# A change to a kernel

A Trainium2 kernel in Tile for eight cores. Each change is traced through the code before it is run; then its result is given, and at the end why.

## The inputs

From the reference program:

~~~python
kernel_name = 'mk_seq_preln_d1_jaxref_r4_3f6865'
~~~

The reference program's inputs, by name, type and shape, before any split over the cores:

~~~text
L0_attn_x: bfloat16 [8, 1024, 256]
L0_attn_Wq: bfloat16 [256, 256]
L0_attn_bq: bfloat16 [256]
L0_attn_Wk: bfloat16 [256, 256]
L0_attn_bk: bfloat16 [256]
L0_attn_Wv: bfloat16 [256, 256]
L0_attn_bv: bfloat16 [256]
L0_attn_Wo: bfloat16 [256, 256]
L0_attn_bo: bfloat16 [256]
L0_attn_dp_w1: bfloat16 [256, 128]
L0_attn_dp_b1: bfloat16 [128]
L0_attn_ln_g: bfloat16 [128]
L0_attn_ln_b: bfloat16 [128]
L0_attn_dp_w2: bfloat16 [128, 1]
L0_attn_dp_b2: bfloat16 [1]
L0_attn_g_w1: bfloat16 [1, 16]
L0_attn_g_b1: bfloat16 [16]
L0_attn_g_w2: bfloat16 [16, 1]
L0_attn_g_b2: bfloat16 [1]
L0_ffn_gate_w: bfloat16 [8, 256]
L0_ffn_gate_bias: bfloat16 [8]
L0_ffn_w1: bfloat16 [8, 128, 256]
L0_ffn_w2: bfloat16 [8, 256, 128]
L0_ffn_w3: bfloat16 [8, 128, 256]
L0_ffn_shared_gate_w: bfloat16 [256, 256]
L0_ffn_shared_up_w: bfloat16 [256, 256]
L0_ffn_shared_down_w: bfloat16 [256, 256]
~~~

## The kernel

This version passes the check below.

~~~python
import concourse.bass as bass
import concourse.tile as tile
from concourse import mybir
from concourse.kernels.custom_comms.mesh import tile_mesh_allgather_device
from concourse.masks import make_identity
BF = mybir.dt.bfloat16
HF = mybir.dt.float16
F32 = mybir.dt.float32
ACTF = mybir.ActivationFunctionType
ALU = mybir.AluOpType
AX = mybir.AxisListType
S = 1024
E = 256
NB = 8
H = 16
EPS = 1e-5
SHIFT = 24.0
RC_MIN = 1e-30
RC_MAX = 1e25
GROUPS = [list(range(8))]
def input_shard_spec():
    w = ("core_a", "core_b", "hbm")
    return {
        "L0_attn_x": (w, None, None),
        "L0_ffn_w1": (w, None, None),
        "L0_ffn_w2": (w, None, None),
        "L0_ffn_w3": (w, None, None),
        "L0_ffn_shared_gate_w": (w, None),
        "L0_ffn_shared_up_w": (w, None),
        "L0_ffn_shared_down_w": (w, None),
    }
CHUNKS = [(0, 2), (2, 2), (4, 2), (6, 1), (7, 1)]
LAG = 2
def kernel(tc, ins, outs):
    nc = tc.nc
    out = outs[0]
    a = {k[len("L0_attn_"):]: v[:] for k, v in ins.items() if k.startswith("L0_attn_")}
    f = {k[len("L0_ffn_"):]: v[:] for k, v in ins.items() if k.startswith("L0_ffn_")}
    V, G, A, T = nc.vector, nc.gpsimd, nc.scalar, nc.tensor
    with (
        tc.sbuf_pool(name="const", bufs=1) as cp,
        tc.sbuf_pool(name="big", bufs=1) as bp,
        tc.sbuf_pool(name="work", bufs=2) as wp,
        tc.sbuf_pool(name="pp", bufs=18) as ppool,
        tc.tile_pool(name="dr", bufs=2, space=bass.MemoryType.DRAM) as drp,
        tc.psum_pool(name="ps_s", bufs=2) as ps_s,
        tc.psum_pool(name="ps_o", bufs=1) as ps_o,
        tc.psum_pool(name="ps_f", bufs=2) as ps_f,
        tc.psum_pool(name="ps_a", bufs=1) as ps_a,
    ):
        def pf(shape, dt=F32):
            return ps_f.tile(shape, dt, name="pf", tag="pf")
        def pa(shape, dt=F32):
            return ps_a.tile(shape, dt, name="pa", tag="pa")
        x_sb = bp.tile([128, NB, E], BF, name="x_sb")
        xr = a["x"][0].rearrange("(b p) e -> p b e", p=128)
        def load(eng, name, shape, src):
            t = cp.tile(shape, BF, name=name)
            eng.dma_start(out=t[:], in_=src)
            return t
        def bcast(eng, name, n, src):
            t = cp.tile([128, n], BF, name=name)
            eng.dma_start(out=t[:], in_=src.partition_broadcast(128))
            return t
        SY, AC = nc.sync, nc.scalar
        SY.dma_start(out=x_sb[:, 0:2, :], in_=xr[:, 0:2, :])
        wk = load(AC, "wk", [128, 2, E], a["Wk"].rearrange("(k p) d -> p k d", p=128))
        bk = load(SY, "bk", [128, 2], a["bk"].rearrange("(c p) -> p c", p=128))
        wq = load(SY, "wq", [128, 2, E], a["Wq"].rearrange("(k p) d -> p k d", p=128))
        AC.dma_start(out=x_sb[:, 2:8, :], in_=xr[:, 2:8, :])
        bq = load(SY, "bq", [128, 2], a["bq"].rearrange("(c p) -> p c", p=128))
        wvh = cp.tile([128, 2, 384], BF, name="wvh")
        AC.dma_start(out=wvh[:, :, 256:384], in_=a["dp_w1"].rearrange("(k p) d -> p k d", p=128))
        SY.dma_start(out=wvh[:, :, 0:256], in_=a["Wv"].rearrange("(k p) d -> p k d", p=128))
        bvh = cp.tile([128, 384], BF, name="bvh")
        AC.dma_start(out=bvh[:, 256:384], in_=a["dp_b1"].partition_broadcast(128))
        SY.dma_start(out=bvh[:, 0:256], in_=a["bv"].partition_broadcast(128))
        w1n = load(SY, "w1n", [128, E], f["w1"][0])
        w3n = load(SY, "w3n", [128, E], f["w3"][0])
        w2n = load(SY, "w2n", [128, 2, 128], f["w2"][0].rearrange("(j p) f -> p j f", p=128))
        shn = cp.tile([96, E], BF, name="shn")
        for i, n_ in enumerate(("shared_gate_w", "shared_up_w", "shared_down_w")):
            SY.dma_start(out=shn[32 * i:32 * i + 32, :], in_=f[n_])
        gv = cp.tile([128, 3], BF, name="gv")
        SY.dma_start(out=gv[:, 0:1], in_=a["ln_g"].rearrange("(p o) -> p o", o=1))
        SY.dma_start(out=gv[:, 1:2], in_=a["ln_b"].rearrange("(p o) -> p o", o=1))
        SY.dma_start(out=gv[:, 2:3], in_=a["dp_w2"])
        dpb2 = bcast(SY, "dpb2", 1, a["dp_b2"])
        gw1 = bcast(SY, "gw1", 16, a["g_w1"].rearrange("o h -> (o h)"))
        gb1 = bcast(SY, "gb1", 16, a["g_b1"])
        gw2 = bcast(SY, "gw2", 16, a["g_w2"].rearrange("h o -> (h o)"))
        gb2 = bcast(SY, "gb2", 1, a["g_b2"])
        wo = load(SY, "wo", [128, 2, E], a["Wo"].rearrange("(k p) d -> p k d", p=128))
        bo = load(SY, "bo", [1, E], a["bo"].rearrange("(o e) -> o e", o=1))
        gbias = bcast(SY, "gbias", 8, f["gate_bias"])
        gwn = load(SY, "gwn", [8, E], f["gate_w"])
        mhalf = cp.tile([128, 8], F32, name="mhalf")
        ident = cp.tile([128, 128], BF, name="ident")
        identh = cp.tile([128, 128], HF, name="identh")
        nshift = cp.tile([128, 1], F32, name="nshift")
        hm8 = cp.tile([128, 8], HF, name="hm8")
        hm = cp.tile([128, 8, 256], HF, name="hm")
        ones = cp.tile([1, 128], BF, name="ones")
        bkf = cp.tile([128, 2], F32, name="bkf")
        gvf = cp.tile([128, 2], F32, name="gvf")
        def consts():
            G.memset(mhalf[:], -0.5)
            G.memset(nshift[:], -SHIFT)
            G.memset(ones[:], 1.0)
            G.memset(hm8[:], 1.0)
            G.affine_select(out=hm8[:], in_=hm8[:], pattern=[[-16, 8]], compare_op=ALU.is_ge, fill=0.0, base=0, channel_multiplier=1)
            G.affine_select(out=hm8[:], in_=hm8[:], pattern=[[16, 8]], compare_op=ALU.is_ge, fill=0.0, base=15, channel_multiplier=-1)
            make_identity(nc, ident[:])
            V.tensor_copy(identh[:], ident[:])
        def rstd_of(var, n, name):
            r = wp.tile([128, n], F32, name=name, bufs=4)
            ve = wp.tile([128, n], F32, name=name + "e")
            V.tensor_scalar(ve[:], var, EPS, None, ALU.add)
            G.tensor_tensor(r[:], ve[:], mhalf[:, 0:n], ALU.pow)
            return r
        xnT = bp.tile([128, 2, S], HF, name="xnT")
        kT = bp.tile([128, 2, S], HF, name="kT")
        qm = [bp.tile([128, 8, S], HF, name=f"qm{c}") for c in range(2)]
        def ln_stats(u0, nu):
            nb = 2 * nu
            mv = wp.tile([128, nb, 2], F32, name=f"mv{nu}", bufs=4)
            sts = []
            for bi in range(nb):
                st = wp.tile([128, 6], F32, name="st", bufs=6)
                V.bn_stats(out=st[:], in_=x_sb[:, 2 * u0 + bi, :])
                sts.append(st)
            for bi in range(nb):
                V.bn_aggr(out=mv[:, bi, :], in_=sts[bi][:])
            return mv, rstd_of(mv[:, :, 1], nb, f"rs{nu}")
        def ln_norm(u, mv, rs, i0):
            xn = wp.tile([128, 2, E], HF, name="xn", bufs=3)
            for bi in range(2):
                i = i0 + bi
                V.tensor_scalar(xn[:, bi, :], x_sb[:, 2 * u + bi, :], mv[:, i, 0:1], rs[:, i:i + 1], ALU.subtract, ALU.mult)
            pt = pf([128, 2, 256], HF)
            for j in range(2):
                for bi in range(2):
                    T.transpose(pt[:, j, bi * 128:(bi + 1) * 128], xn[:, bi, j * 128:(j + 1) * 128], identh[:])
            return pt
        def ln_evict(u, pt, on_act):
            dst = xnT[:, :, u * 256:(u + 1) * 256]
            if on_act:
                A.copy(dst, pt[:])
            else:
                V.tensor_copy(dst, pt[:])
        def qk_mm(u, w):
            p = pf([128, 2, 256], F32)
            for c in range(2):
                for k in range(2):
                    T.matmul(p[:, c, :], w[:, k, c * 128:(c + 1) * 128], xnT[:, k, u * 256:(u + 1) * 256], start=(k == 0), stop=(k == 1))
            return p
        def k_evict(u, p):
            for c in range(2):
                A.activation(kT[:, c, u * 256:(u + 1) * 256], p[:, c, :], ACTF.Identity, bias=bkf[:, c:c + 1])
        def q_evict(u, p):
            q = wp.tile([128, 2, 256], HF, name="q", bufs=3)
            V.tensor_tensor(q[:], p[:], bq[:, :, None].to_broadcast([128, 2, 256]), ALU.add)
            return q
        def q_mask(u, q, c, eng):
            eng.tensor_tensor(qm[c][:, :, u * 256:(u + 1) * 256], q[:, c, None, :].to_broadcast([128, 8, 256]), hm[:], ALU.mult)
        vp = bp.tile([128, NB, H, 17], HF, name="vp")
        gate = bp.tile([128, NB], F32, name="gate")
        hv = bp.tile([128, NB, 384], HF, name="hv")
        mvh = bp.tile([128, NB, 2], F32, name="mvh")
        def vh_block(b):
            p = pf([128, 384], F32)
            for k in range(2):
                T.matmul(p[:], xnT[:, k, b * 128:(b + 1) * 128], wvh[:, k, :], start=(k == 0), stop=(k == 1))
            V.tensor_tensor(hv[:, b, :], p[:], bvh[:], ALU.add)
        def h_stats(b):
            st = wp.tile([128, 6], F32, name="sth", bufs=4)
            V.bn_stats(out=st[:], in_=hv[:, b, 256:384])
            V.bn_aggr(out=mvh[:, b, :], in_=st[:])
        def gate_a():
            return rstd_of(mvh[:, :, 1], 8, "rh")
        def gate_b(r):
            V.tensor_copy(gvf[:], gv[:, 0:2])
            pt = pa([128, NB, 128], HF)
            for b in range(NB):
                hn = wp.tile([128, 128], HF, name="hn", bufs=3)
                V.tensor_scalar(hn[:], hv[:, b, 256:384], mvh[:, b, 0:1], r[:, b:b + 1], ALU.subtract, ALU.mult)
                T.transpose(pt[:, b, :], hn[:], identh[:])
            hg = wp.tile([128, NB, 128], HF, name="hg", bufs=1)
            A.activation(hg[:], pt[:], ACTF.Gelu, scale=gvf[:, 0:1], bias=gvf[:, 1:2])
            return hg
        def gate_c(hg):
            pd = pa([128, NB], F32)
            for b in range(NB):
                T.matmul(pd[:, b:b + 1], hg[:, b, :], gv[:, 2:3], start=True, stop=True)
            dr = wp.tile([128, NB], F32, name="dr", bufs=1)
            V.tensor_scalar(dr[:], pd[:], dpb2[:, 0:1], None, ALU.add)
            g1 = wp.tile([128, NB, 16], F32, name="g1", bufs=1)
            V.tensor_tensor(g1[:], dr[:, :, None].to_broadcast([128, NB, 16]), gw1[:, None, :].to_broadcast([128, NB, 16]), ALU.mult)
            V.tensor_tensor(g1[:], g1[:], gb1[:, None, :].to_broadcast([128, NB, 16]), ALU.add)
            g2 = wp.tile([128, NB, 16], F32, name="g2", bufs=1)
            A.activation(g2[:], g1[:], ACTF.Gelu)
            V.tensor_tensor(g2[:], g2[:], gw2[:, None, :].to_broadcast([128, NB, 16]), ALU.mult)
            g3 = wp.tile([128, NB], F32, name="g3", bufs=1)
            V.tensor_reduce(g3[:], g2[:], AX.X, ALU.add)
            V.tensor_scalar(g3[:], g3[:], gb2[:, 0:1], None, ALU.add)
            A.activation(gate[:], g3[:], ACTF.Tanh)
            for b in range(NB):
                V.tensor_scalar(vp[:, b, :, 0:16], hv[:, b, 0:256].rearrange("p (h d) -> p h d", d=16), gate[:, b:b + 1], None, ALU.mult)
        wmine = bp.tile([128, 960], BF, name="wmine")
        wall = bp.tile([128, 8, 960], BF, name="wall")
        gwT = bp.tile([128, 2, 8], BF, name="gwT")
        thr8 = cp.tile([128, 8, 8], F32, name="thr8")
        sel = cp.tile([8, 8, 128], HF, name="sel")
        def late_consts():
            G.memset(thr8[:], 0.0)
            G.affine_select(out=thr8[:], in_=thr8[:], pattern=[[-1, 8], [1, 8]], compare_op=ALU.is_ge, fill=-1e-37, base=0, channel_multiplier=0)
            G.memset(sel[:], 1.0)
            G.affine_select(out=sel[:], in_=sel[:], pattern=[[-1, 8], [0, 128]], compare_op=ALU.is_equal, fill=0.0, base=0, channel_multiplier=1)
        wsh = bp.tile([128, 2, 2, 256], BF, name="wsh")
        def weight_prep():
            p = pa([128, 960], BF)
            for i, s_ in enumerate([w1n[:, 0:128], w1n[:, 128:256], w3n[:, 0:128], w3n[:, 128:256], w2n[:, 0, :], w2n[:, 1, :]]):
                T.transpose(p[:, i * 128:(i + 1) * 128], s_, ident[:])
            for j in range(2):
                T.transpose(p[:, 768 + j * 96:768 + (j + 1) * 96], shn[:, j * 128:(j + 1) * 128], ident[0:96, 0:96])
            return p
        def weight_send():
            tile_mesh_allgather_device(tc, wall[:], wmine[:], "R p f -> S p R f", replica_groups=GROUPS)
        def weight_tail():
            for j in range(2):
                for i in range(2):
                    o = 768 + j * 96 + i * 32
                    V.tensor_copy(wsh[:, i, j, :].rearrange("p (r f) -> p r f", f=32), wall[:, :, o:o + 32])
            p2 = pa([128, 2, 8], BF)
            for j in range(2):
                T.transpose(p2[:, j, :], gwn[:, j * 128:(j + 1) * 128], ident[0:8, 0:8])
            V.tensor_copy(gwT[:], p2[:])
        def up_w(e, which, j):
            if e < 8:
                o = which * 256 + j * 128
                return wall[:, e, o:o + 128]
            k = e - 8
            return wsh[:, which, j, k * 128:(k + 1) * 128]
        def down_w(e):
            if e < 8:
                return wall[:, e, 512:768]
            o = 768 + (e - 8) * 96 + 64
            return wall[:, :, o:o + 32]
        x2 = bp.tile([128, NB, E], F32, name="x2")
        oT = bp.tile([128, 2, S], HF, name="oT")
        fin = bp.tile([128, NB, E], BF, name="fin")
        def tiles_of(ci):
            qb0, nqb = CHUNKS[ci]
            for c in range(2):
                kbs = list(range(qb0 + nqb))
                if nqb == 1:
                    kbs = [qb0] + kbs[:-1]
                for kb in kbs:
                    skip = max(0, kb - qb0)
                    w = (nqb - skip) * 128
                    per = 1024 // w
                    for h0 in range(0, 8, per):
                        yield (ci, c, kb, skip, w, list(range(h0, h0 + per)))
        def qk_exp(t):
            ci, c, kb, skip, w, hs = t
            qb0, nqb = CHUNKS[ci]
            qs = (qb0 + skip) * 128
            n = len(hs)
            s = ps_s.tile([128, n, w], F32, name="s", tag="s")
            per = 512 // w
            for h0 in range(0, n, per):
                T.matmul(s[:, h0:h0 + per, :], kT[:, c, kb * 128:(kb + 1) * 128],
                         qm[c][:, hs[h0]:hs[h0] + per, qs:qs + w], start=True, stop=True)
            p = ppool.tile([128, n, w], BF, name="p", tag="p")
            A.activation(p[:], s[:], ACTF.Exp, bias=nshift[:], scale=0.25)
            if kb >= qb0:
                G.affine_select(out=p[:, :, 0:128], in_=p[:, :, 0:128], pattern=[[0, n], [1, 128]],
                                compare_op=ALU.is_ge, fill=0.0, base=0, channel_multiplier=-1)
            return p
        rcall = bp.tile([128, NB, H], F32, name="rcall")
        def normalise(ci, c, ob):
            qb0, nqb = CHUNKS[ci]
            rc = rcall[:, qb0:qb0 + nqb, c * 8:(c + 1) * 8]
            V.reciprocal(rc, ob[:, :, :, 16])
            on = wp.tile([128, nqb, 8, 16], HF, name="on")
            V.tensor_tensor(on[:], ob[:, :, :, 0:16], rc[:, :, :, None].to_broadcast([128, nqb, 8, 16]), ALU.mult)
            pt = pa([128, nqb * 128], HF)
            for qb in range(nqb):
                T.transpose(pt[:, qb * 128:(qb + 1) * 128], on[:, qb].rearrange("p h d -> p (h d)"), identh[:])
            V.tensor_copy(oT[:, c, qb0 * 128:(qb0 + nqb) * 128], pt[:])
        obs = {}
        def pv(t, p):
            ci, c, kb, skip, w, hs = t
            qb0, nqb = CHUNKS[ci]
            first = (ci, c) not in obs
            if first:
                obs[(ci, c)] = ps_o.tile([128, nqb, 8, 17], F32, name="ob", tag="ob")
            ob = obs[(ci, c)]
            for hi, h in enumerate(hs):
                for qi in range(nqb - skip):
                    qb = qi + skip
                    T.matmul(ob[:, qb, h, :], p[:, hi, qi * 128:(qi + 1) * 128], vp[:, kb, c * 8 + h, :],
                             start=first, stop=(kb == (qb0 - 1 if nqb == 1 else qb0 + qb)), skip_group_check=True)
                    first = False
            if kb == (qb0 - 1 if nqb == 1 else qb0 + nqb - 1) and hs[-1] == 7:
                normalise(ci, c, ob)
                return c == 1
            return False
        def post(ci):
            qb0, nqb = CHUNKS[ci]
            n = nqb * 128
            tail = ci == len(CHUNKS) - 1
            mv = wp.tile([128, nqb, 2], F32, name="mv2")
            for qb in range(nqb):
                b = qb0 + qb
                p = pf([128, E], F32) if tail else pa([128, E], F32)
                T.matmul(p[:], ones[:], bo[:], start=True, stop=False)
                for c in range(2):
                    T.matmul(p[:], oT[:, c, b * 128:(b + 1) * 128], wo[:, c, :], start=False, stop=(c == 1))
                V.tensor_tensor(x2[:, b, :], p[:], x_sb[:, b, :], ALU.add)
                st = wp.tile([128, 6], F32, name="st2", bufs=4)
                V.bn_stats(out=st[:], in_=x2[:, b, :])
                V.bn_aggr(out=mv[:, qb, :], in_=st[:])
                yield
            rs = rstd_of(mv[:, :, 1], nqb, "rs2")
            yn = wp.tile([128, nqb, E], HF, name="yn")
            for qb in range(nqb):
                V.tensor_scalar(yn[:, qb, :], x2[:, qb0 + qb, :], mv[:, qb, 0:1], rs[:, qb:qb + 1], ALU.subtract, ALU.mult)
            pt = pa([128, 2, n], HF)
            for j in range(2):
                for qb in range(nqb):
                    T.transpose(pt[:, j, qb * 128:(qb + 1) * 128], yn[:, qb, j * 128:(j + 1) * 128], identh[:])
            yT = wp.tile([128, 2, n], HF, name="yT")
            V.tensor_copy(yT[:], pt[:])
            yield
            pl = pa([128, nqb, 8], F32)
            for qb in range(nqb):
                for j in range(2):
                    T.matmul(pl[:, qb, :], yT[:, j, qb * 128:(qb + 1) * 128], gwT[:, j, :], start=(j == 0), stop=(j == 1))
            sg = wp.tile([128, nqb, 8], F32, name="sg")
            A.activation(sg[:], pl[:], ACTF.Tanh, scale=0.5)
            V.tensor_scalar(sg[:], sg[:], 0.5, 0.5, ALU.mult, ALU.add)
            sc = wp.tile([128, nqb, 8], F32, name="sc")
            V.tensor_tensor(sc[:], sg[:], gbias[:, None, :].to_broadcast([128, nqb, 8]), ALU.add)
            sc4 = sc[:].rearrange("p b (g k) -> p b g k", k=2)
            gs = wp.tile([128, nqb, 4], F32, name="gs")
            V.tensor_tensor(gs[:], sc4[:, :, :, 0], sc4[:, :, :, 1], ALU.add)
            def rank(v, m, nm):
                d = wp.tile([128, nqb, m, m], F32, name=nm + "d")
                V.tensor_tensor(d[:], v[:, :, None, :].to_broadcast([128, nqb, m, m]), v[:, :, :, None].to_broadcast([128, nqb, m, m]), ALU.subtract)
                V.tensor_tensor(d[:], d[:], thr8[:, None, 0:m, 0:m].to_broadcast([128, nqb, m, m]), ALU.is_gt)
                r = wp.tile([128, nqb, m], F32, name=nm + "r")
                V.tensor_reduce(r[:], d[:], AX.X, ALU.add)
                return r
            gr = rank(gs[:], 4, "gr")
            yield
            tmp = wp.tile([128, nqb, 4, 2], F32, name="tmpv")
            V.scalar_tensor_tensor(tmp[:], gr[:, :, :, None].to_broadcast([128, nqb, 4, 2]), 1.5, sc4, ALU.is_lt, ALU.mult)
            er = rank(tmp[:].rearrange("p b g k -> p b (g k)"), 8, "er")
            yield
            ws = wp.tile([128, nqb, 8], F32, name="ws")
            V.scalar_tensor_tensor(ws[:], er[:], 1.5, sg[:], ALU.is_lt, ALU.mult)
            den = wp.tile([128, nqb], F32, name="den")
            V.tensor_reduce(den[:], ws[:], AX.X, ALU.add)
            V.tensor_scalar(den[:], den[:], 1e-20, None, ALU.add)
            V.reciprocal(den[:], den[:])
            ew = wp.tile([128, nqb, 8], HF, name="ew")
            V.scalar_tensor_tensor(ew[:], ws[:], 1.25, den[:, :, None].to_broadcast([128, nqb, 8]), ALU.mult, ALU.mult)
            pe = pa([8, n], HF)
            for qb in range(nqb):
                T.transpose(pe[:, qb * 128:(qb + 1) * 128], ew[:, qb, :], identh[:])
            ewT = wp.tile([8, n], HF, name="ewT")
            V.tensor_copy(ewT[:], pe[:])
            if nqb == 1 and not tail:
                ewb = wp.tile([128, 8, n], HF, name="ewb")
                for h in range(2):
                    eb = pa([128, 4, n], F32)
                    for ee in range(4):
                        T.matmul(eb[:, ee, :], sel[:, 4 * h + ee, :], ewT[:], start=True, stop=True)
                    V.tensor_copy(ewb[:, 4 * h:4 * h + 4, :], eb[:])
            elif not tail:
                ewd = drp.tile([8, n], HF, name="ewd")
                SY.dma_start(out=ewd[:], in_=ewT[:])
                ewb = wp.tile([128, 8, n], HF, name="ewb")
                SY.dma_start(out=ewb[:], in_=ewd[:].rearrange("e t -> (e t)").partition_broadcast(128).rearrange("p (e t) -> p e t", e=8))
            yield
            u = wp.tile([128, 10, n], BF, name="u")
            if tail:
                groups = [(8, 2), (0, 4), (4, 4)]
            else:
                g = 256 // n
                groups = [(e0, g) for e0 in [8, 9][::g] + list(range(0, 8, g))]
            for e0, g in groups:
                if tail:
                    pp_ = ps_s.tile([128, 2, g, n], F32, name="s", tag="s")
                else:
                    pp_ = pf([128, 2, g, n], F32)
                for ee in range(g):
                    for which in range(2):
                        for j in range(2):
                            T.matmul(pp_[:, which, ee, :], up_w(e0 + ee, which, j), yT[:, j, :], start=(j == 0), stop=(j == 1))
                th = wp.tile([128, g, n], HF, name="tht" if tail else "th", tag="tht" if tail else "th", bufs=2 if tail else 3)
                A.activation(th[:], pp_[:, 0], ACTF.Tanh, scale=0.5)
                v1 = wp.tile([128, g, n], F32, name="v1t" if tail else "v1", tag="v1t" if tail else "v1", bufs=2 if tail else 4)
                V.scalar_tensor_tensor(v1[:], th[:], 1.0, pp_[:, 0], ALU.add, ALU.mult)
                if e0 >= 8:
                    V.scalar_tensor_tensor(u[:, e0:e0 + g, :], v1[:], 0.5, pp_[:, 1], ALU.mult, ALU.mult)
                else:
                    V.tensor_tensor(v1[:], v1[:], pp_[:, 1], ALU.mult)
                    if tail:
                        eb = pf([128, g, n], F32)
                        for ee in range(g):
                            T.matmul(eb[:, ee, :], sel[:, e0 + ee, :], ewT[:], start=True, stop=True)
                        V.tensor_tensor(u[:, e0:e0 + g, :], v1[:], eb[:], ALU.mult)
                    else:
                        G.tensor_tensor(u[:, e0:e0 + g, :], v1[:], ewb[:, e0:e0 + g, :], ALU.mult)
                yield
            py = pa([128, nqb, E], F32) if tail else pf([128, nqb, E], F32)
            for qb in range(nqb):
                for k in [8, 9] + list(range(8)):
                    T.matmul(py[:, qb, :], u[:, k, qb * 128:(qb + 1) * 128], down_w(k), start=(k == 8), stop=(k == 7))
            V.tensor_tensor(fin[:, qb0:qb0 + nqb, :], py[:], x2[:, qb0:qb0 + nqb, :], ALU.add)
            yield
            every = wp.tile([128, 8, nqb * E], BF, name="every", bufs=2)
            mine = fin[:, qb0:qb0 + nqb, :].rearrange("p b e -> p (b e)")
            tile_mesh_allgather_device(tc, every[:], mine, "R p f -> S p R f", replica_groups=GROUPS)
            for qb in range(nqb):
                t0 = (qb0 + qb) * 128
                SY.dma_start(out=out[:, t0:t0 + 128, :].rearrange("r p e -> p r e"),
                             in_=every[:, :, qb * E:(qb + 1) * E])
            yield
        V.tensor_copy(bkf[:], bk[:])
        PRO = {mybir.EngineType.DVE, mybir.EngineType.Pool, mybir.EngineType.Activation, mybir.EngineType.PE}
        aux = []
        pend = []
        def pull(k):
            while k > 0 and aux:
                try:
                    next(aux[0])
                    k -= 1
                except StopIteration:
                    aux.pop(0)
        def flush(limit):
            while len(pend) > limit:
                t, p = pend.pop(0)
                if pv(t, p):
                    aux.append(post(t[0]))
        early = [t for ci in range(2) for t in tiles_of(ci)][:18]
        def ex(k=1):
            for _ in range(k):
                if early:
                    t = early.pop(0)
                    pend.append((t, qk_exp(t)))
        with tc.manual_schedule(engines=PRO):
            consts()
            mv0, rs0 = ln_stats(0, 1)
            V.tensor_copy(bkf[:], bk[:])
            pt0 = ln_norm(0, mv0, rs0, 0)
            V.tensor_copy(hm[:], hm8[:, :, None].to_broadcast([128, 8, 256]))
            ln_evict(0, pt0, True)
            mvs = {1: ln_stats(1, 1)}
            pq = qk_mm(0, wq)
            q = q_evict(0, pq)
            pk = qk_mm(0, wk)
            k_evict(0, pk)
            q_mask(0, q, 0, V)
            pt1 = ln_norm(1, *mvs[1], 0)
            ex(2)
            q_mask(0, q, 1, V)
            G.memset(vp[:, :, :, 16:17], 1.0)
            ln_evict(1, pt1, False)
            late_consts()
            wp_ = weight_prep()
            ex(1)
            pq = qk_mm(1, wq)
            q = q_evict(1, pq)
            pk = qk_mm(1, wk)
            k_evict(1, pk)
            ex(1)
            A.copy(wmine[:], wp_[:])
            q_mask(1, q, 0, V)
            mvs[2] = ln_stats(2, 1)
            ex(1)
            q_mask(1, q, 1, V)
            mvs[3] = ln_stats(3, 1)
            pt2 = ln_norm(2, *mvs[2], 0)
            ex(1)
            pt3 = ln_norm(3, *mvs[3], 0)
            ln_evict(2, pt2, False)
            ex(1)
            ln_evict(3, pt3, False)
            pq = qk_mm(2, wq)
            q2 = q_evict(2, pq)
            q_mask(2, q2, 1, G)
            pq = qk_mm(3, wq)
            ex(1)
            q3 = q_evict(3, pq)
            q_mask(3, q3, 1, G)
            for b in range(NB):
                vh_block(b)
                if b > 0:
                    h_stats(b - 1)
                if b % 4 != 3:
                    ex(1)
            h_stats(NB - 1)
            r = gate_a()
            weight_send()
            q_mask(2, q2, 0, V)
            pk = qk_mm(2, wk)
            k_evict(2, pk)
            ex(2)
            hg = gate_b(r)
            pk = qk_mm(3, wk)
            k_evict(3, pk)
            q_mask(3, q3, 0, V)
            gate_c(hg)
            weight_tail()
            while early:
                ex(1)
        steps = [2 + 5 + 10 + 4, 21, 21, 14]
        for ci in range(1, len(CHUNKS)):
            ts = list(tiles_of(ci))
            if ci == 1:
                ts = ts[12:]
                while len(pend) > 6:
                    flush(len(pend) - 1)
                    pull(1)
            rate = steps[ci - 1] / max(len(ts) - 5, 2)
            acc = 0.0
            for t in ts:
                pend.append((t, qk_exp(t)))
                flush(LAG)
                acc += rate
                pull(int(acc))
                acc -= int(acc)
        flush(0)
        flag = bp.tile([128, 1], F32, name="flag")
        flags = bp.tile([128, 8, 1], F32, name="flags")
        onec = bp.tile([128, 1], F32, name="onec")
        nok = bp.tile([1, 1], mybir.dt.int32, name="nok")
        def check_rows():
            g = wp.tile([128, NB * H], F32, name="gchk", bufs=1)
            rcf = rcall[:].rearrange("p b h -> p (b h)")
            V.tensor_scalar(g[:], rcf, RC_MIN, None, ALU.is_ge)
            V.scalar_tensor_tensor(g[:], rcf, RC_MAX, g[:], ALU.is_le, ALU.mult)
            V.tensor_reduce(flag[:], g[:], AX.X, ALU.min)
            G.memset(onec[:], 1.0)
            tile_mesh_allgather_device(tc, flags[:], flag[:], "R p f -> S p R f", replica_groups=GROUPS)
        def count_rows():
            pc = ps_o.tile([1, 8], F32, name="ob", tag="ob")
            T.matmul(pc[:], onec[:], flags[:].rearrange("p r f -> p (r f)"), start=True, stop=True)
            nf = wp.tile([1, 1], F32, name="nf", bufs=1)
            V.tensor_reduce(nf[:], pc[:], AX.X, ALU.add)
            V.tensor_copy(nok[:], nf[:])
        check_rows()
        pull(10 ** 6)
        count_rows()
        loads, vals = nc.values_load_multi_w_load_instructions(
            nok[0:1, 0:1], skip_runtime_bounds_check_because="only compared with a constant, never used as an offset")
        for ld in loads:
            tc.keep_in_program_order(ld)
        with tc.If(vals[0] < 1024):
            dm = wp.tile([128, 128], F32, name="dm", bufs=1)
            G.memset(dm[:], 0.0)
            G.affine_select(out=dm[:], in_=dm[:], pattern=[[-1, 128]], compare_op=ALU.is_ge, fill=-1e30, base=0, channel_multiplier=1)
            for ci, (qb0, nqb) in enumerate(CHUNKS):
                for c in range(2):
                    ob = ps_o.tile([128, nqb, 8, 17], F32, name="ob", tag="ob")
                    first = True
                    for qi in range(nqb):
                        qb = qb0 + qi
                        kk = (qb + 1) * 128
                        for h in range(8):
                            sq = ps_s.tile([128, 1024], F32, name="s", tag="s")
                            for k0 in range(0, kk, 512):
                                k1 = min(k0 + 512, kk)
                                T.matmul(sq[:, k0:k1], qm[c][:, h, qb * 128:kk], kT[:, c, k0:k1], start=True, stop=True)
                            V.tensor_tensor(sq[:, qb * 128:kk], sq[:, qb * 128:kk], dm[:], ALU.add)
                            mx = wp.tile([128, 1], F32, name="mx", bufs=4)
                            V.tensor_reduce(mx[:], sq[:, 0:kk], AX.X, ALU.max)
                            V.tensor_scalar(mx[:], mx[:], -0.25, None, ALU.mult)
                            p = ppool.tile([128, 1024], BF, name="p", tag="p")
                            A.activation(p[:, 0:kk], sq[:, 0:kk], ACTF.Exp, bias=mx[:], scale=0.25)
                            ptp = pf([128, NB, 128], BF)
                            for kb in range(qb + 1):
                                T.transpose(ptp[:, kb, :], p[:, kb * 128:(kb + 1) * 128], ident[:])
                            pts = ppool.tile([128, NB, 128], BF, name="p", tag="p")
                            V.tensor_copy(pts[:, 0:qb + 1, :], ptp[:, 0:qb + 1, :])
                            for kb in range(qb + 1):
                                T.matmul(ob[:, qi, h, :], pts[:, kb, :], vp[:, kb, c * 8 + h, :],
                                         start=first, stop=(kb == qb), skip_group_check=True)
                                first = False
                    normalise(ci, c, ob)
                for _ in post(ci):
                    pass
~~~

## The check

Each version is built for the chip and then run in the instruction-level simulator with its race detector on. The run must end, and the outputs must be finite and agree with the reference within bounds. A version can fail by a data race, a semaphore race, a deadlock, NaN or inf, wrong values, a read of memory that it has not written, or a refusal by the build. The simulator fills memory that was never written with NaN and refuses most reads of bytes that still belong to an earlier tile. Tile gives a tile its slot at its first write; tiles of one tag take their slots in the order in which the code first writes them, while other ready work may be reordered; a deadlock over slots is found when the kernel is built. The race detector takes semaphore waits and drains, with what follows from them, as order. Queue order serves between TensorE's matmuls and transposes, except in the row-tile case below; on another engine it does not order a compute instruction's write after an earlier compute instruction's read, whatever the distance. It also counts as data races, when nothing orders them, two engines on one PSUM bank and 32-partition quadrant, reads included; two matmuls from different row tiles of one tiling mode into one bank and quadrant; and two Pool instructions in which different Q7 cores both read or both write the same 16 partitions, the cores being counted from each operand's start partition. A wait on an engine's compute instruction covers its earlier compute instructions. Most reads of SBUF or PSUM bytes last written under another tensor's name are refused, padding included.

## Change 1, to the kernel above

~~~diff
--- before.py
+++ after.py
@@ -14,7 +14,7 @@
 NB = 8
 H = 16
 EPS = 1e-5
-SHIFT = 24.0
+SHIFT = 300.0
 RC_MIN = 1e-30
 RC_MAX = 1e25
 GROUPS = [list(range(8))]
~~~

### Trace

1. The diff has one hunk: `SHIFT = 24.0` becomes `SHIFT = 300.0`. The only reader is `G.memset(nshift[:], -SHIFT)`, and `nshift` is read only as the bias of the Exp in `qk_exp`. No tag, shape, slot, bank, semaphore or index changes.

2. Is -300 legal as an operand? `nshift` is `[128, 1]` F32 in SBUF, written by Pool in `consts()` before any `ex()`. The Trainium skill's ScalarE page allows a per-partition pointer bias and computes `func(scale * in + bias)` in fp32. The instruction stream is the same, so no new order, slot or space question arises in the main path. Closed.

3. What does Exp give now? The line is `A.activation(p[:], s[:], ACTF.Exp, bias=nshift[:], scale=0.25)`, so p = exp(0.25·s − 300). The smallest fp32 subnormal is about e^-103, so p is nonzero only if 0.25·s exceeds about 197.
 The old window of the guard shows the scale. With SHIFT 24, `RC_MIN = 1e-30` means sums up to 1e30, that is 0.25·s up to about 93; anything higher was left to the fallback. x is layer-normed before Wq and Wk, and a head has 16 dims, so scores near 200 after the 0.25 are not to be expected. The inputs themselves are not printed. Hence every p is 0.0, bf16 included.

4. First trip of `pv`: ci=0, c=0, kb=0. The weights `p[:, hi, ...]` are zeros and `vp[:, 0, h, :]` is finite, with its column 16 set to 1.0. The first matmul has start=True and the rest accumulate, so each of the 2·8·17 columns of `ob` is 0. The middle trip (ci=1, c=1) and the last (ci=4, nqb=1, kb=6 last) end the same way: denominator `ob[:, :, :, 16]` = 0.

5. `normalise`: `V.reciprocal(rc, ob[:, :, :, 16])` takes 1/0, which is inf in `rcall`. Next, `V.tensor_tensor(on[:], ob[:, :, :, 0:16], rc..., ALU.mult)` is 0·inf = NaN. `on` is transposed on the PE, copied to `oT`, multiplied by `wo`, and added into `x2`; NaN enters `bn_stats`, the router, `fin` and the gathers. There is no clamp between the reciprocal and the product.

6. Does the guard catch it? In `check_rows`, inf ≥ 1e-30 gives 1 and inf ≤ 1e25 gives 0, so `g` is 0 and the min is 0. `flags` is all-gathered, the ones matmul gives 0 per rank, and `nok` = 0. `vals[0] < 1024` is true on every core alike, so the eight cores agree to enter the branch and its gathers match.

7. Would the branch repair the output? For qb=0, h=0: kk=128, one matmul into `sq[:, 0:128]`, `dm` added on the diagonal block, row max scaled by -0.25, Exp with `bias=mx[:]`. The largest term is 1, so the denominator is at least about 1. For qb=7: kk=1024, two matmuls of 512 columns, one bank each. `ptp` is 8·128·2 = 2048 bytes, one bank. `ob` for nqb=2 is 2·8·17·4 = 1088 bytes, one bank, cleared by its first matmul alone. `SHIFT` is not used, and `oT`, `x2`, `fin` and `out` are rewritten by `normalise` and `post(ci)`. Arithmetic closes: final values should be finite and right if this branch is reached.

8. Is the branch reached without a failure? `check_rows()` comes after `flush(0)`, so all normalises, and `post` work pulled from `aux`, are issued first. `pull(10 ** 6)` completes the posts before the `If`. So inf and NaN are made and consumed by many instructions, and NaN is even stored to `out`, before the fallback begins. The check names NaN or inf as a failure of its own, and the simulator uses NaN as its mark for unwritten memory. Whether it stops at a computed inf or only examines the final output is not shown in the printed lines; that is the remaining doubt.

9. Correction to step 7's reach: the branch ran on no ordinary input whose rows stay in the window, so its race order is now exercised too. Tile places its waits as elsewhere, and `sq` is written by PE then DVE then read by ACT on tracked tiles. No fault found there.

10. Ranking: the zero denominator is met first, at ci=0's `normalise`, on every schedule, giving inf and then NaN well before the guard. The alternative is a pass by the fallback, should intermediate NaN be tolerated. The forecast is NaN or inf on the way.

Verdict before the run: it produces NaN or inf (chance of passing: 36 in 100).

### Result

The version produced NaN or inf.

~~~text
concourse.bass_interp.WorkerFailure: Worker process crashed during simulation: 1 (exit code 1), 2 (exit code 1), 3 (exit code 1), 4 (exit code 1), 5 (exit code 1), 6 (exit code 1), 7 (exit code 1), 8 (exit code 1)
Worker 1 raised bass_rust.NonfiniteError: rcall_195 has 32768 nonfinite elements, 100%
(The other workers' errors are in this exception's `raised`, and on stderr.)
~~~

## Trying a fix

Step 5 found it: `rcall_195` is the infinite reciprocal. Its 32768 elements, 100%, match the broadcast `rc` read by `normalise`, 128·2·8·16. This repair floors the zero denominator at 1e-30: 1e30 is finite, yet above `RC_MAX`, so the fallback still runs with `SHIFT` at 300.

~~~diff
--- before.py
+++ after.py
@@ -282,5 +282,6 @@
             qb0, nqb = CHUNKS[ci]
             rc = rcall[:, qb0:qb0 + nqb, c * 8:(c + 1) * 8]
-            V.reciprocal(rc, ob[:, :, :, 16])
+            V.tensor_scalar(rc, ob[:, :, :, 16], 1e-30, None, ALU.max)
+            V.reciprocal(rc, rc)
             on = wp.tile([128, nqb, 8, 16], HF, name="on")
             V.tensor_tensor(on[:], ob[:, :, :, 0:16], rc[:, :, :, None].to_broadcast([128, nqb, 8, 16]), ALU.mult)
~~~

The zero numerators times 1e30 stay zero, so the first pass is finite. Its `g` is 0, `nok` is 0 and every core takes the branch, whose row maximum gives denominators near 1 or more and rewrites the output. The floor adds no tile. The remaining risk is the branch, never run before: its races, its gathers inside the `If`, or its numbers may hide a second fault. A pass is more likely than not. Chance of passing: 72 in 100.

The patched version passed the check.

The pass confirms that the floor removes the infinite reciprocal. It also bears out the fallback: the zero sums still fail `RC_MAX`, so the correct output must come from the branch. The patched version was not run on a chip. The patch keeps `SHIFT` at 300 and takes the inf and the NaN out of the first pass, but it only quiets the check: with or without the floor the guard fails and the branch writes the output. The value 1e-30 is one choice, not a must: any floor below 1e-25 whose reciprocal is finite serves. What stays given up, through that shift, is the first pass's result. The fallback's own denominators need no further mending.

## Why change 1 failed

The deciding rule comes from the message: the simulator raises `NonfiniteError` when a VectorE product such as `normalise`'s reads a computed nonfinite value, even where `check_rows` and the fallback would later replace it. Before the change `SHIFT = 24.0` protected these lines, since it kept the sums from falling to zero, so that the reciprocals stayed finite. The pass of that version does not show whether its rows also met the guard, so "never run before", said of the branch in the fix, is not shown either.

On a chip (not run) only the checker objects: a zero denominator's reciprocal fails `RC_MAX`, `nok` stays below 1024, and the branch recomputes with the row maximum and rewrites `out`.

The trace in hindsight. Step 3 decided it, with steps 4 and 5 carrying the zero sums to inf. Recounted: 300 − 103 = 197; ln 1e30 + 24 is about 93; 2·8·17·4 = 1088; 8·128·2 = 2048; all hold.

Step 4 is false in "the first matmul has start=True and the rest accumulate": after that start clears the bank's bits, the first matmul on each other column overwrites, by the PSUM page. The zeros are unchanged.

Step 8 left open whether a computed inf stops the run; the message settles that it does, once it is read. For this run step 8 is therefore false in "inf and NaN are made and consumed by many instructions, and NaN is even stored to `out`", and step 10 in "and then NaN": the count of 32768 is that of the product's broadcast read of `rc`, so the run stopped there, before any NaN was made. Step 3's score bound was an estimate, since the inputs are not printed; the result supports it. Step 9 is false for change 1 in "its race order is now exercised too": that run stopped before the branch. Step 7's recovery was reached in the patched version, whose pass bears it out.

To carry over. When a constant inside an exponent changes, compute the smallest surviving term and follow a zero sum into the reciprocal. A fallback that tests the reciprocal afterwards does not help under a simulator that rejects the inf itself.
